# A change to a kernel

A Trainium2 kernel in raw Bass for eight cores. Each change is traced through the code before it is run; then its result is given, and at the end why.

## The inputs

From the reference program:

~~~python
kernel_name = 'mk_decoder_postln_d1_seqx_r8_ba1f30'
~~~

The reference program's inputs, by name, type and shape, before any split over the cores:

~~~text
x: float32 [32, 64, 512]
ctx_4096: float32 [32, 64, 512]
L0_attn_q_codes: int32 [512, 4096]
L0_attn_q_scales: float32 [4, 4096]
L0_attn_k_codes: int32 [512, 1024]
L0_attn_k_scales: float32 [4, 1024]
L0_attn_v_codes: int32 [512, 1024]
L0_attn_v_scales: float32 [4, 1024]
L0_attn_o_codes: int32 [4096, 512]
L0_attn_o_scales: float32 [32, 512]
L0_ffn_Wg: float32 [1376, 512]
L0_ffn_Wu: float32 [1376, 512]
L0_ffn_Wd: float32 [512, 1376]
L0_ffn_ag: float32 [1376]
L0_ffn_au: float32 [1376]
L0_ffn_ad: float32 [512]
~~~

## The kernel

This version passes the check below. Parts that the changes do not touch are left out, as marked.

~~~python
from contextlib import ExitStack
import numpy as np
import concourse.bass as bass
from concourse import mybir
F32 = mybir.dt.float32
F16 = mybir.dt.float16
BF16 = mybir.dt.bfloat16
ALU = mybir.AluOpType
ACT = mybir.ActivationFunctionType
AX = mybir.AxisListType
P = 128
CORES = 8
BATCH, SEQ, HID = 32, 64, 512
NH, NKV, HD = 32, 8, 128
REP = NH // NKV
SEQS = BATCH // CORES
TOK = SEQS * SEQ
TILES = TOK // P
KC = HID // P
BLOCKS = REP + 2
REST = KC - 1
K, V = 4, 5
QUERY = (0, 1, 2, 3)
S_ROWS_AT = K
BLOCK_W = KC * HD
QKV_W = BLOCKS * BLOCK_W
OUT_W = REP * HID
PIECE = 2
PIECES = BLOCKS // PIECE
PIECEWISE = 2
HALF = P // 2
RING = 3
WF_LOAD = 2
LOADED_AHEAD = 3
S_UNIT = 256.0
X_HALVES = (slice(0, KC // 2), slice(KC // 2, KC))
INTER = 1376
IC = -(-INTER // P)
IC_FIRST = 3
IC_LAST = 4
FFN_W = 2 * HID + HID
EPS = 1e-5
C_SCALE = float(SEQ) ** -0.5
# ... lines 44 to 85 left out
def decoder_layer(nc, w_qkv, w_out, s_qkv, s_out, s_parts, x_t, x_nat, ctx_nat, ctx_tr, w_ffn, a_gate, a_up, a_down,
                  table_d, mask_d, ident_d, out_d):
    steps = schedule()
    with ExitStack() as ctx:
        def sb(name, shape, dt):
            return ctx.enter_context(nc.sbuf_tensor(name, shape, dt))
        def pb(name, cols):
            return ctx.enter_context(nc.psum_tensor(name, [P, cols], F32))
        def sem(name):
            return ctx.enter_context(nc.semaphore(name))
# ... lines 96 to 107 left out
        xl = sb("xl", [P, KC, TOK], F16)
        table = sb("table", [P, 2, SEQ], F32)
        ident = sb("ident", [P, P], F32)
        identb = sb("identb", [P, P], BF16)
        mask32 = sb("mask32", [P, SEQ], F32)
        mask = sb("mask", [P, 8, SEQ], BF16)
        part = sb("part", [P, 3, 2, TOK], F32)
        q_all = sb("q_all", [P, 2, REP, TOK], F32)
        k_all = sb("k_all", [P, 2, TOK], F32)
        v_all = sb("v_all", [P, 2, TOK], F32)
        q_rot = sb("q_rot", [P, 2, 2, SEQS, 2, SEQ], F32)
        q_js = sb("q_js", [P, 2, SEQS, 2, SEQ], F32)
        q_sw = sb("q_sw", [P, 2, SEQS, 2, SEQ], F32)
        k_rot = sb("k_rot", [P, 2, TOK], F32)
        k_js = sb("k_js", [P, TOK], F32)
        k_sw = sb("k_sw", [P, TOK], F32)
        vt = sb("vt", [P, 2, TILES, HD], F32)
        top = sb("top", [P, 2, 8], F32)
        prob = sb("prob", [P, 2, 8, SEQ], F32)
        total = sb("total", [P, 2, 8], F32)
        inv = sb("inv", [P, 2, 8], F32)
        pn = sb("pn", [P, 2, 8, SEQ], F32)
        pt = sb("pt", [P, 2, TILES, REP * SEQ], F32)
        oh = sb("oh", [P, 2, TILES, REP, P], F16)
        ol = sb("ol", [P, 2, TILES, REP, P], F16)
        c32 = x32[:].rearrange("p k c -> p (k c)").rearrange("p (t f) -> p t f", t=TILES)
        ch = sb("ch", [P, TILES, HID], F16)
        cl = sb("cl", [P, TILES, HID], F16)
        ct = sb("ct", [P, KC, SEQS, SEQ], F32)
        late = s_rows[:].rearrange("p a m c -> p (a m c)")
        late32 = late.bitcast(F32)
# ... lines 139 to 145 left out
        spare = sb("spare", [P, 1], F32)
        negmax = sb("negmax", [P, 16], F32)
        csum = sb("csum", [P, 16], F32)
        cinv = sb("cinv", [P, 16], F32)
        cp = part[:].rearrange("p a c t -> p a (c t)")
        cth = sb("cth", [P, KC, SEQS, SEQ], F16)
        ctl = sb("ctl", [P, KC, SEQS, SEQ], F16)
        cph = late[:, 4 * TILES * HID:4 * TILES * HID + 3 * HID].rearrange("p (a f) -> p a f", a=3)
        cpl = late[:, 4 * TILES * HID + 3 * HID:4 * TILES * HID + 6 * HID].rearrange("p (a f) -> p a f", a=3)
# ... lines 155 to 160 left out
        au = sb("au", [P, IC], F32)
        ad = sb("ad", [P, HID], F32)
        gate, h32 = pn[:, 0].rearrange("p (a n) k -> p a (n k)", a=2), pn[:, 1].rearrange("p (a n) k -> p a (n k)", a=2)
        hh = sb("hh", [P, 2, TOK], F16)
        hl = sb("hl", [P, 2, TOK], F16)
        y = prob[:].rearrange("p a n k -> p a (n k)")
        r3, x3 = x1, r2
        ring = [pb(f"ring{i}", 512) for i in range(RING)]
        ps_s = pb("ps_s", 512)
        ps_p = pb("ps_p", 512)
        ps_o = pb("ps_o", 512)
        acc = [pb(f"acc{j}", HID) for j in range(TILES)]
        w_in = [[sem(f"w_in{g}_{i}") for i in range(PIECES if g < PIECEWISE else 1)] for g in range(NKV)]
        wo_in = [sem(f"wo_in{g}") for g in range(NKV)]
        s_in = [sem("s_in0"), sem("s_in1")]
        s_top_ready, s_split, s_sent = sem("s_top_ready"), sem("s_split"), sem("s_sent")
        wo_centered, wo_scaled, out_done = sem("wo_centered"), sem("wo_scaled"), sem("out_done")
        f_in = [sem(f"f_in{i}") for i in range(0, IC, WF_LOAD)]
        x_in = [sem("x_in0"), sem("x_in1")]
        res_in, const_in, scale_in, s32_in = sem("res_in"), sem("const_in"), sem("scale_in"), sem("s32_in")
        ctx_in, small_in = sem("ctx_in"), sem("small_in")
        consts, xh_ready, xl_ready, centered = sem("consts"), sem("xh_ready"), sem("xl_ready"), sem("centered")
        sums, act_scaled, dve_scaled = sem("sums"), sem("act_scaled"), sem("dve_scaled")
        q_rotated, q_crossed, q_final = sem("q_rotated"), sem("q_crossed"), sem("q_final")
        q_swapped = [sem("q_swapped0"), sem("q_swapped1")]
        k_rotated, k_swapped, k_final = sem("k_rotated"), sem("k_swapped"), sem("k_final")
        scores, top_ready, exp_ready = sem("scores"), sem("top_ready"), sem("exp_ready")
        inv_ready, pn_ready = sem("inv_ready"), sem("pn_ready")
        v_turned, v_ready, p_turned, pt_ready = sem("v_turned"), sem("v_ready"), sem("p_turned"), sem("pt_ready")
        values, oh_ready, ol_ready = sem("values"), sem("oh_ready"), sem("ol_ready")
        idle_ready, half_ready = sem("idle_ready"), sem("half_ready")
        ch_ready, cl_ready = sem("ch_ready"), sem("cl_ready")
        dve_step = sem("dve_step")
        x1h_ready, x1l_ready, cinv_ready = sem("x1h_ready"), sem("x1l_ready"), sem("cinv_ready")
        var_ready, rstd_ready, x1_ready = sem("var_ready"), sem("rstd_ready"), sem("x1_ready")
        c_scores, c_max, c_exp, c_turned = sem("c_scores"), sem("c_max"), sem("c_exp"), sem("c_turned")
        cph_ready, cpl_ready, c_values, un_ready = sem("cph_ready"), sem("cpl_ready"), sem("c_values"), sem("un_ready")
        cth_ready, ctl_ready, r2_ready = sem("cth_ready"), sem("ctl_ready"), sem("r2_ready")
        un_turned, x2_ready, x2_turned = sem("un_turned"), sem("x2_ready"), sem("x2_turned")
        x2h_ready, x2l_ready = sem("x2h_ready"), sem("x2l_ready")
        gu_done, gate_ready, h32_ready, hh_ready, hl_ready = (
            sem("gu_done"), sem("gate_ready"), sem("h32_ready"), sem("hh_ready"), sem("hl_ready"))
        down_done, y_ready, r3_ready = sem("down_done"), sem("y_ready"), sem("r3_ready")
        stats_ready, mean_ready = sem("stats_ready"), sem("mean_ready")
        x3_ready, out_sent = sem("x3_ready"), sem("out_sent")
        UNITS = SEQS * KC
        def unit(u):
            return u // (2 * KC), u // KC % 2, u % KC
        def rows_of(half):
            return slice(half * HALF, (half + 1) * HALF)
        c_bank = [bank[:] for bank in ring]
        t_bank = [ps_s[:], ps_p[:]]
        v_bank = [bank[:, 0:SEQ] for bank in acc]
        x_bank = ps_o[:]
        y_bank = [bank[:] for bank in acc]
        def o_bank(g, j):
            return ring[0] if g == NKV - 1 and j == 1 else ps_o
        x2_bank = [ring[2][:], acc[1][:]]
        g_bank = [bank[:, 0:TOK] for bank in ring]
        u_bank = [bank[:, 0:TOK] for bank in (ps_s, ps_p, ps_o)]
        ffn = [(ic, (j,)) for j in range(TILES) for ic in range(IC_FIRST)]
        ffn += [(ic, tuple(range(TILES))) for ic in range(IC_FIRST, IC - IC_LAST)]
        ffn += [(ic, (j,)) for j in range(TILES) for ic in range(IC - IC_LAST, IC)]
        def cols_of(tiles):
            return slice(tiles[0] * P, (tiles[-1] + 1) * P)
        def downs(n):
            return sum(len(tiles) for _, tiles in ffn[:n])
        def split_view(a):
            return a.rearrange("p h (t q) -> p h t q", t=TILES)
        def turned_view(bank):
            return bank[:].rearrange("p (t h q) -> p h t q", t=TILES, h=REP)
        def rotate(engine, out, par, pair, m):
            return engine.tensor_tensor(
                out.rearrange("p s h q -> p h s q"),
                q_all[:, par, 2 * pair:2 * pair + 2, :].rearrange("p h (s q) -> p h s q", s=SEQS),
                table[:, m, :].unsqueeze(1).unsqueeze(1).to_broadcast([P, 2, SEQS, SEQ]), ALU.mult)
        block = ctx.enter_context(nc.Block())
        @block.sync
        def _(sp):
            for arrived, ks in zip(x_in, X_HALVES):
                sp.dma_start(x32[:, ks, :], x_t[:, ks, :]).then_inc(arrived, 16)
            sp.wait_ge(s_split, 2)
            sp.dma_start(s_parts[0].rearrange("m g (h n) -> (g h) m n", h=REP), s16[:]).then_inc(s_sent, 16)
            for what, g, i in steps:
                if what == "project" and i == S_ROWS_AT:
                    if g == 0:
                        sp.wait_ge(s_sent, 16)
# ... lines 248 to 268 left out
        def _(pool):
            def load_qkv(g):
                width = QKV_W // len(w_in[g])
                for i, arrived in enumerate(w_in[g]):
                    cols = slice(i * width, (i + 1) * width)
                    pool.dma_start(w[:, g, cols], w_qkv[g, :, cols]).then_inc(arrived, 16)
            def load_out(g):
                pool.dma_start(wo[:, g, :], w_out[g]).then_inc(wo_in[g], 16)
            def load_ffn(n):
                part_of = slice(n * WF_LOAD, min(IC, (n + 1) * WF_LOAD))
                pool.wait_ge(sums, 2 * BLOCKS * (n + 1))
                pool.dma_start(wf[:, part_of, :], w_ffn[:, part_of, :]).then_inc(f_in[n], 16)
            load_qkv(0)
            for g in range(1, LOADED_AHEAD):
# ... lines 283 to 288 left out
            for what, g, i in steps:
                par = g % 2
                if what == "project":
                    if i == QUERY[0] and g + LOADED_AHEAD < NKV + 1:
                        if g + LOADED_AHEAD < NKV:
                            load_qkv(g + LOADED_AHEAD)
                        load_out(g + LOADED_AHEAD - 1)
                    if i in (QUERY[0], QUERY[2]) and 0 <= 2 * (g - 5) + i // 2 < len(f_in):
                        load_ffn(2 * (g - 5) + i // 2)
                elif what == "cross_q":
# ... lines 299 to 319 left out
            for n in range(3 * TILES):
                norm, j = n // TILES, n % TILES
                if n == TILES:
                    for u in range(UNITS):
                        pool.wait_ge(c_exp, u + 1)
                        nc.gpsimd.tensor_tensor(cinv[:, u:u + 1], csum[:, u:u + 1], minus_one[:],
                                                ALU.pow).then_inc(cinv_ready, 1)
# ... lines 327 to 331 left out
        def _(act):
# ... lines 333 to 345 left out
            for what, g, i in steps:
                par = g % 2
                if what == "project":
# ... lines 349 to 351 left out
                    act.wait_ge(sums, 2 * n + 1)
                    nc.scalar.activation(part[:, n % 3, 0, :], ring[2 * n % RING][:, 0:TOK], ACT.Copy,
                                         scale=sc_qkv[:, g, i, 0:1]).then_inc(act_scaled, 1)
                    if n == 3:
                        act.wait_ge(const_in, 48)
                        nc.scalar.activation(identb[:], ident[:], ACT.Copy)
                        nc.scalar.activation(mask[:], mask32[:].unsqueeze(1).to_broadcast([P, 8, SEQ]),
                                             ACT.Copy).then_inc(consts, 1)
                elif what == "finish_k" and g == NKV - 1:
                    act.wait_ge(ctx_in, 32)
                    nc.scalar.activation(ch[:], c32, ACT.Copy).then_inc(ch_ready, 1)
                    nc.scalar.activation(cth[:], ct[:], ACT.Copy).then_inc(cth_ready, 1)
                elif what == "exp":
# ... lines 365 to 367 left out
                    for n in range(4 * i, 4 * i + 4):
                        ins = nc.scalar.activation(prob[:, par, n, :], ps_s[:, n * SEQ:(n + 1) * SEQ], ACT.Exp,
                                                   bias=top[:, par, n:n + 1], scale=float(HD) ** -0.5,
                                                   accum_out=total[:, par, n:n + 1])
                    ins.then_inc(exp_ready, 1)
                elif what == "rotate_q":
                    act.wait_ge(q_crossed, 2 * g + i + 1)
                    if g >= 1:
                        act.wait_ge(q_final, 2 * (g - 1) + i + 1)
                    for upper, lower in ((0, HALF), (HALF, 0)):
                        nc.scalar.activation(q_sw[upper:upper + HALF, i], q_js[lower:lower + HALF, i],
                                             ACT.Copy).then_inc(q_swapped[i], 1)
                elif what == "finish_q" and i == 1:
                    act.wait_ge(k_rotated, g + 1)
                    if g >= 1:
# ... lines 383 to 391 left out
                                         ACT.Copy).then_inc(v_ready, 1)
                elif what == "transpose_p":
                    act.wait_ge(p_turned, g + 1)
                    if g >= 2:
                        act.wait_ge(values, 2 * (g - 1))
                    nc.scalar.activation(pt[:, par], ps_p[:].rearrange("p (t c) -> p t c", t=TILES),
                                         ACT.Copy).then_inc(pt_ready, 1)
                elif what == "split":
                    act.wait_ge(values, 2 * g + i + 1)
                    if g >= 2:
                        act.wait_ge(out_done, REP * (g - 1))
                    nc.scalar.activation(split_view(oh[:, par, i]), turned_view(o_bank(g, i)), ACT.Copy).then_inc(oh_ready, 1)
            def x1_high(j):
                act.wait_ge(x1_ready, j + 1)
                nc.scalar.activation(x1h[:, j, :], x1[:, j, :], ACT.Copy, scale=C_SCALE).then_inc(x1h_ready, 1)
            def x2_high(j):
                act.wait_ge(x2_turned, j + 1)
                nc.scalar.activation(x2h[:, :, j * P:(j + 1) * P], x2_bank[j].rearrange("p (k c) -> p k c", k=KC),
                                     ACT.Copy).then_inc(x2h_ready, 1)
            x1_high(0)
            for u in range(UNITS + 5):
                if u == 4:
                    x1_high(1)
                if 2 <= u < UNITS + 2:
                    v = u - 2
                    act.wait_ge(c_turned, v + 1)
                    if v >= 3:
                        act.wait_ge(c_values, v - 2)
                    nc.scalar.activation(cph[:, v % 3, :], t_bank[v % 2], ACT.Copy).then_inc(cph_ready, 1)
                if u < UNITS:
                    act.wait_ge(c_max, u + 1)
                    if u >= 3:
                        act.wait_ge(c_turned, u - 2)
                    nc.scalar.activation(cp[:, u % 3, :], c_bank[u % 3], ACT.Exp, bias=negmax[:, u:u + 1],
                                         accum_out=csum[:, u:u + 1]).then_inc(c_exp, 1)
                if u >= 5:
                    v = u - 5
                    j, half, n = unit(v)
                    act.wait_ge(c_values, v + 1)
                    act.wait_ge(cinv_ready, v + 1)
                    nc.scalar.activation(un[:, j, n, rows_of(half)], v_bank[v % 2], ACT.Copy,
                                         scale=cinv[:, v:v + 1]).then_inc(un_ready, 1)
                if u == UNITS + 3:
                    x2_high(0)
            nc.scalar.activation(spare[:], minus_half[:], ACT.Silu)
            act.wait_ge(small_in, 48)
            for n in range(len(ffn) + 1):
                if n < len(ffn):
                    ic, tiles = ffn[n]
                    act.wait_ge(gu_done, 2 * n + 1)
                    if n >= 2:
                        act.wait_ge(h32_ready, n - 1)
                    nc.scalar.activation(gate[:, n % 2, cols_of(tiles)], g_bank[n % 3][:, cols_of(tiles)], ACT.Silu,
                                         scale=ag[:, ic:ic + 1]).then_inc(gate_ready, 1)
                if n >= 1:
                    cols, par = cols_of(ffn[n - 1][1]), (n - 1) % 2
                    act.wait_ge(h32_ready, n)
                    if n >= 3:
                        act.wait_ge(down_done, downs(n - 2))
                    nc.scalar.activation(hh[:, par, cols], h32[:, par, cols], ACT.Copy).then_inc(hh_ready, 1)
                if n == IC_FIRST - 1:
                    x2_high(1)
        @block.vector
        def _(dve):
            count = [0]
            def step(ins):
                count[0] += 1
                ins.then_inc(dve_step, 1)
                dve.wait_ge(dve_step, count[0])
            def center(g, i):
                dve.wait_ge(w_in[g][i % len(w_in[g])], 16)
                cols = slice(i * PIECE * BLOCK_W, (i + 1) * PIECE * BLOCK_W)
                nc.vector.tensor_scalar(w[:, g, cols], w[:, g, cols], -8.0, None,
                                        ALU.add).then_inc(centered, 1)
            nc.vector.memset(idle, 0.0).then_inc(idle_ready, 1)
            for n, ks in enumerate(X_HALVES):
                dve.wait_ge(xh_ready, n + 1)
                nc.vector.tensor_tensor(xl[:, ks, :], x32[:, ks, :], xh[:, ks, :], ALU.subtract).then_inc(xl_ready, 1)
                center(0, n)
            for i in range(len(X_HALVES), PIECES):
                center(0, i)
            dve.wait_ge(scale_in, 16)
            for what, g, i in steps:
                par = g % 2
                if what == "project":
# ... lines 477 to 489 left out
                    for c in range(1, KC):
                        if c == KC // 2:
                            dve.wait_ge(sums, 2 * n + 2)
                        if c > 1:
                            dve.wait_ge(dve_scaled, REST * n + c - 1)
                        bank = ring[(2 * n + c // 2) % RING]
                        nc.vector.scalar_tensor_tensor(
                            out if c == KC - 1 else part[:, n % 3, 0, :], bank[:, c % 2 * TOK:(c % 2 + 1) * TOK],
                            sc_qkv[:, g, i, c:c + 1], part[:, n % 3, 0, :], ALU.mult, ALU.add
                        ).then_inc(dve_scaled, 1)
                elif what == "scale_out":
                    codes, parity = wo[:, g, :], g % 2
                    if i == 0:
                        dve.wait_ge(wo_in[g], 16)
                        nc.vector.tensor_scalar(codes, codes, -8.0, None, ALU.add).then_inc(wo_centered, 1)
                    elif i == 1:
                        dve.wait_ge(wo_centered, g + 1)
                        dve.wait_ge(s_in[parity], 16 * (g // 2 + 1))
                        if g >= 2:
                            dve.wait_ge(out_done, REP * (g - 1))
                        nc.vector.tensor_tensor(wo_low[:, parity, :], codes, s_rows[:, parity, 1, :],
                                                ALU.mult).then_inc(wo_scaled, 1)
                    else:
                        dve.wait_ge(wo_scaled, 2 * g + 1)
                        nc.vector.tensor_tensor(codes, codes, s_rows[:, parity, 0, :], ALU.mult).then_inc(wo_scaled, 1)
                elif what == "center":
                    center(g, i)
                elif what == "rotate_k":
# ... lines 518 to 522 left out
                    for m, out in ((1, k_js[:]), (0, k_rot[:, par])):
                        ins = nc.vector.tensor_tensor(
                            out.rearrange("p (s q) -> p s q", s=SEQS), k_all[:, par].rearrange("p (s q) -> p s q", s=SEQS),
                            table[:, m, :].unsqueeze(1).to_broadcast([P, SEQS, SEQ]), ALU.mult)
                    ins.then_inc(k_rotated, 1)
                elif what == "rotate_q":
                    dve.wait_ge(dve_scaled, REST * (BLOCKS * g + QUERY[2 * i + 1] + 1))
                    if g == 0:
                        dve.wait_ge(const_in, 48)
                    if g >= 2:
                        dve.wait_ge(scores, g - 1)
                    rotate(nc.vector, q_rot[:, par, i], par, i, 0).then_inc(q_rotated, 1)
                elif what == "finish_k":
                    dve.wait_ge(k_rotated, g + 1)
                    dve.wait_ge(k_swapped, 2 * (g + 1))
                    nc.vector.tensor_tensor(k_rot[:, par], k_rot[:, par], k_sw[:], ALU.add).then_inc(k_final, 1)
                elif what == "top":
                    dve.wait_ge(scores, g + 1)
                    if g >= 2:
                        dve.wait_ge(exp_ready, 2 * g - 2)
                    nc.vector.tensor_reduce(top[:, par], ps_s[:].rearrange("p (n k) -> p n k", n=8), AX.X, ALU.max,
                                            negate=True).then_inc(top_ready, 1)
                    dve.wait_ge(top_ready, 2 * g + 1)
                    nc.vector.tensor_scalar(top[:, par], top[:, par], float(HD) ** -0.5, None,
                                            ALU.mult).then_inc(top_ready, 1)
                elif what == "normalise":
                    dve.wait_ge(exp_ready, 2 * g + 2)
                    if g >= 2:
                        dve.wait_ge(pn_ready, g - 1)
                    nc.vector.reciprocal(inv[:, par], total[:, par]).then_inc(inv_ready, 1)
                elif what == "split":
                    dve.wait_ge(oh_ready, 2 * g + i + 1)
                    nc.vector.tensor_tensor(split_view(ol[:, par, i]), turned_view(o_bank(g, i)), split_view(oh[:, par, i]),
                                            ALU.subtract).then_inc(ol_ready, 1)
            def bn_stats(norm, j, src):
                return nc.vector.bn_stats(stats[:, norm, j, :], src)
            def mean_and_variance(norm, j):
                return nc.vector.bn_aggr(meanvar[:, norm, j, :], stats[:, norm, j, :])
            def variance(norm, j, src):
                step(bn_stats(norm, j, src))
                step(mean_and_variance(norm, j))
                add_eps(norm, j)
            def add_eps(norm, j):
                nc.vector.tensor_scalar(meanvar[:, norm, j, 1:2], meanvar[:, norm, j, 1:2], EPS, None,
                                        ALU.add).then_inc(var_ready, 1)
            def normalise(norm, j, dst, src):
                dve.wait_ge(var_ready, norm * TILES + j + 1)
                dve.wait_ge(rstd_ready, norm * TILES + j + 1)
                return nc.vector.tensor_scalar(dst, src, meanvar[:, norm, j, 0:1], rstd[:, norm, j:j + 1],
                                               ALU.subtract, ALU.mult)
            def residual1(j):
                dve.wait_ge(out_done, REP * (NKV - 1) + 2 * j + 2)
                return nc.vector.scalar_tensor_tensor(r2[:, j, :], acc[j][:], 1.0 / S_UNIT, r2[:, j, :], ALU.mult, ALU.add)
            def x1_low(j):
                dve.wait_ge(x1h_ready, j + 1)
                dve.wait_ge(x1_ready, j + 1)
                nc.vector.scalar_tensor_tensor(x1l[:, j, :], x1[:, j, :], C_SCALE, x1h[:, j, :], ALU.mult,
                                               ALU.subtract).then_inc(x1l_ready, 1)
            dve.wait_ge(res_in, 16)
            step(residual1(0))
            variance(0, 0, r2[:, 0, :])
            step(residual1(1))
            normalise(0, 0, x1[:, 0, :], r2[:, 0, :]).then_inc(x1_ready, 1)
            bn_stats(0, 1, r2[:, 1, :]).then_inc(stats_ready, 1)
            x1_low(0)
            dve.wait_ge(stats_ready, 1)
            step(mean_and_variance(0, 1))
            add_eps(0, 1)
            def residual2(j):
                dve.wait_ge(un_turned, j + 1)
                nc.vector.tensor_tensor(r2[:, j, :], x_bank, x1[:, j, :], ALU.add).then_inc(r2_ready, 1)
            def x2_low(j):
                dve.wait_ge(x2h_ready, j + 1)
                cols = slice(j * P, (j + 1) * P)
                nc.vector.tensor_tensor(x2l[:, :, cols], x2_bank[j].rearrange("p (k c) -> p k c", k=KC),
                                        x2h[:, :, cols], ALU.subtract).then_inc(x2l_ready, 1)
            for u in range(UNITS + 2):
                if u < UNITS:
                    dve.wait_ge(c_scores, u + 1)
                    nc.vector.tensor_reduce(negmax[:, u:u + 1], c_bank[u % 3], AX.X, ALU.max,
                                            negate=True).then_inc(c_max, 1)
                if 2 <= u < UNITS + 2:
                    v = u - 2
                    dve.wait_ge(cph_ready, v + 1)
                    nc.vector.tensor_tensor(cpl[:, v % 3, :], t_bank[v % 2], cph[:, v % 3, :],
                                            ALU.subtract).then_inc(cpl_ready, 1)
                if u == 2:
                    normalise(0, 1, x1[:, 1, :], r2[:, 1, :]).then_inc(x1_ready, 1)
                if u == 5:
                    x1_low(1)
                if u == UNITS - 2:
                    residual2(0)
                if u == UNITS - 1:
                    dve.wait_ge(r2_ready, 1)
                    variance(1, 0, r2[:, 0, :])
                if u == UNITS:
                    normalise(1, 0, x2[:, 0, :], r2[:, 0, :]).then_inc(x2_ready, 1)
            x2_low(0)
            residual2(1)
            dve.wait_ge(r2_ready, 2)
            variance(1, 1, r2[:, 1, :])
            dve.wait_ge(small_in, 48)
            def scaled_down(j):
                dve.wait_ge(down_done, downs(len(ffn) - IC_LAST * (TILES - 1 - j)))
                nc.vector.tensor_tensor(y[:, j, :], y_bank[j], ad[:], ALU.mult).then_inc(y_ready, 1)
            def last_sum(j):
                dve.wait_ge(y_ready, j + 1)
                nc.vector.tensor_tensor(r3[:, j, :], y[:, j, :], x2[:, j, :], ALU.add).then_inc(r3_ready, 1)
            for n in range(len(ffn) + 1):
                if n < len(ffn):
                    ic, tiles = ffn[n]
                    cols = cols_of(tiles)
                    dve.wait_ge(gu_done, 2 * n + 2)
                    dve.wait_ge(gate_ready, n + 1)
                    if n >= 2:
                        dve.wait_ge(hl_ready, n - 1)
                    nc.vector.scalar_tensor_tensor(h32[:, n % 2, cols], u_bank[n % 3][:, cols], au[:, ic:ic + 1],
                                                   gate[:, n % 2, cols], ALU.mult, ALU.mult).then_inc(h32_ready, 1)
                if n >= 1:
                    cols, par = cols_of(ffn[n - 1][1]), (n - 1) % 2
                    dve.wait_ge(hh_ready, n)
                    nc.vector.tensor_tensor(hl[:, par, cols], h32[:, par, cols], hh[:, par, cols],
                                            ALU.subtract).then_inc(hl_ready, 1)
                if n == 0:
# ... lines 647 to 663 left out
            for j in range(TILES):
                normalise(2, j, x3[:, j, :], r3[:, j, :]).then_inc(x3_ready, 1)
        @block.tensor
        def _(pe):
            def free_bank(n):
                if n >= RING:
                    before = n - RING
                    pe.wait_ge(dve_scaled, before // 2 * REST + (1, REST)[before % 2])
            def hold_clock(a, bank, count):
                for _ in range(count):
                    nc.tensor.matmul(bank[:], a[:, 0:P], a, start=True, stop=True)
            pe.wait_ge(idle_ready, 1)
            hold_clock(idle, ps_o, 11)
            for what, g, i in steps:
                par = g % 2
                if what == "project":
                    pe.wait_ge(centered, PIECES * g + i // PIECE + 1)
                    for c in range(KC):
                        unit_n = 2 * (BLOCKS * g + i) + c // 2
                        if c % 2 == 0:
                            free_bank(unit_n)
                            pe.wait_ge(xl_ready, c // 2 + 1)
                        out = ring[unit_n % RING][:, c % 2 * TOK:(c % 2 + 1) * TOK]
                        lhs = w[:, g, i * BLOCK_W + c * HD:i * BLOCK_W + (c + 1) * HD]
                        nc.tensor.matmul(out, lhs, xh[:, c, :], start=True, stop=False)
                        m = nc.tensor.matmul(out, lhs, xl[:, c, :], start=False, stop=True)
                        if c % 2 == 1:
                            m.then_inc(sums, 1)
                elif what == "hold":
                    if g == 0:
                        hold_clock(idle, ps_o, i)
                    else:
                        free_bank(2 * BLOCKS * NKV + 1)
                        hold_clock(idle, ring[1], i)
                elif what == "output":
                    j, first = i // 2, i % 2 * 2
                    pe.wait_ge(wo_scaled, 2 * g + 2)
                    pe.wait_ge(ol_ready, 2 * g + j + 1)
                    for h in range(first, first + 2):
                        cols = slice(h * HID, (h + 1) * HID)
                        high, low = wo[:, g, cols], wo_low[:, par, cols]
                        begin, end = g == 0 and h == 0, g == NKV - 1 and h == REP - 1
                        nc.tensor.matmul(acc[j][:], oh[:, par, j, h, :], high, start=begin, stop=False)
                        nc.tensor.matmul(acc[j][:], oh[:, par, j, h, :], low, start=False, stop=False)
                        ins = nc.tensor.matmul(acc[j][:], ol[:, par, j, h, :], high, start=False, stop=end)
                    ins.then_inc(out_done, 1)
                elif what == "scores":
                    if g == 0:
# ... lines 712 to 715 left out
                    pe.wait_ge(q_final, 2 * g + 2)
                    nc.tensor.matmul(ps_s[:], identb[:], mask[:].rearrange("p n k -> p (n k)"), start=True, stop=False)
                    for s in range(SEQS):
                        for pair in range(2):
                            n = (s // 2) * 4 + pair * 2 + s % 2
                            ins = nc.tensor.matmul(
                                ps_s[:, n * SEQ:(n + 1) * SEQ], q_rot[:, par, pair, s].rearrange("p h q -> p (h q)"),
                                k_rot[:, par, s * SEQ:(s + 1) * SEQ], start=False, stop=(s == SEQS - 1 and pair == 1))
                    ins.then_inc(scores, 1)
                elif what == "transpose_v":
                    pe.wait_ge(dve_scaled, REST * (BLOCKS * g + V + 1))
# ... lines 727 to 729 left out
                    for t in range(TILES):
                        ins = nc.tensor.transpose(ps_s[:, t * P:(t + 1) * P], v_all[:, par, t * P:(t + 1) * P], ident[:])
                    ins.then_inc(v_turned, 1)
                elif what == "transpose_p":
                    pe.wait_ge(pn_ready, g + 1)
                    if g >= 1:
                        pe.wait_ge(pt_ready, g)
                    for n in range(4):
                        ins = nc.tensor.transpose(ps_p[:, n * P:(n + 1) * P],
                                                  pn[:, par, 2 * n:2 * n + 2, :].rearrange("p b k -> p (b k)"), ident[:])
                    ins.then_inc(p_turned, 1)
                elif what == "values":
                    pe.wait_ge(pt_ready, g + 1)
                    pe.wait_ge(v_ready, g + 1)
                    if o_bank(g, i) is ring[0]:
                        free_bank(2 * BLOCKS * NKV)
                    elif 2 * g + i >= 1:
                        pe.wait_ge(ol_ready, 2 * g + i)
                    for t in range(TILES):
                        ins = nc.tensor.matmul(o_bank(g, i)[:, t * TOK:(t + 1) * TOK], vt[rows_of(i), par, t, :],
                                               pt[rows_of(i), par, t, :], start=True, stop=True)
                    ins.then_inc(values, 1)
            hold_clock(idle, ps_o, 9)
            pe.wait_ge(ctx_in, 32)
            pe.wait_ge(cl_ready, 1)
            pe.wait_ge(ctl_ready, 1)
            def turn_x2(j):
                if j == 1:
                    pe.wait_ge(un_ready, UNITS)
                pe.wait_ge(x2_ready, j + 1)
                for k in range(KC):
                    ins = nc.tensor.transpose(x2_bank[j][:, k * P:(k + 1) * P], x2[:, j, k * P:(k + 1) * P], ident[:])
                ins.then_inc(x2_turned, 1)
            for u in range(UNITS + 7):
                if u < UNITS:
                    j, half, n = unit(u)
                    pe.wait_ge(x1h_ready, j + 1)
                    if u >= 3:
                        pe.wait_ge(c_exp, u - 2)
                    part_of = slice(n * P, (n + 1) * P)
                    for q, (left, right) in enumerate(((ch, x1h), (cl, x1h), (ch, x1l))):
                        if right is x1l:
                            pe.wait_ge(x1l_ready, j + 1)
                        ins = nc.tensor.matmul(c_bank[u % 3], left[rows_of(half), j, part_of], right[rows_of(half), j, :],
                                               start=(q == 0), stop=(q == 2))
                    ins.then_inc(c_scores, 1)
                if 2 <= u < UNITS + 2:
                    v = u - 2
                    pe.wait_ge(c_exp, v + 1)
                    if v >= 2:
                        pe.wait_ge(cpl_ready, v - 1)
                    for k in range(KC):
                        ins = nc.tensor.transpose(t_bank[v % 2][:, k * P:(k + 1) * P], cp[:, v % 3, k * P:(k + 1) * P],
                                                  ident[:])
                    ins.then_inc(c_turned, 1)
                if 5 <= u < UNITS + 5:
                    v = u - 5
                    j, half, n = unit(v)
                    pe.wait_ge(cpl_ready, v + 1)
                    pe.wait_ge(x1_ready, TILES)
                    if v >= 2:
                        pe.wait_ge(un_ready, v - 1)
                    for k in range(KC):
                        rows = slice(k * P, (k + 1) * P)
                        passes = ((cph, cth), (cph, ctl), (cpl, cth))
                        for q, (left, right) in enumerate(passes):
                            ins = nc.tensor.matmul(v_bank[v % 2], left[:, v % 3, rows], right[:, k, 2 * j + half, :],
                                                   start=(k == 0 and q == 0), stop=(k == KC - 1 and q == 2))
                    ins.then_inc(c_values, 1)
                if 7 <= u and unit(u - 7)[1] == 1:
                    j, half, n = unit(u - 7)
                    pe.wait_ge(un_ready, u - 6)
                    if j == 1 and n == 0:
                        pe.wait_ge(r2_ready, 1)
                    ins = nc.tensor.transpose(x_bank[:, n * P:(n + 1) * P], un[:, j, n, :], ident[:])
                    if n == KC - 1:
                        ins.then_inc(un_turned, 1)
                if u == UNITS + 3:
                    turn_x2(0)
            def gate_up(n, ic, m, cols):
                out = (g_bank, u_bank)[m][n % 3]
                for k in range(KC):
                    lhs = wf[:, ic, m * HID + k * P:m * HID + (k + 1) * P]
                    nc.tensor.matmul(out[:, cols], lhs, x2h[:, k, cols], start=(k == 0), stop=False)
                    ins = nc.tensor.matmul(out[:, cols], lhs, x2l[:, k, cols], start=False, stop=(k == KC - 1))
                return ins
            def down(n):
                ic, tiles = ffn[n]
                pe.wait_ge(hl_ready, n + 1)
                for j in tiles:
                    wd = wf[:, ic, 2 * HID:3 * HID]
                    nc.tensor.matmul(y_bank[j], hh[:, n % 2, cols_of((j,))], wd, start=(ic == 0), stop=False)
                    nc.tensor.matmul(y_bank[j], hl[:, n % 2, cols_of((j,))], wd, start=False,
                                     stop=(ic == IC - 1)).then_inc(down_done, 1)
            pe.wait_ge(cpl_ready, UNITS)
            for n in range(len(ffn) + 2):
                if n == IC_FIRST:
# ... lines 827 to 838 left out
                if n == IC_FIRST - 1:
                    turn_x2(1)
                if n >= 2 and n != IC_FIRST:
                    down(n - 2)
def rotary_tables():
    inv_freq = (1.0 / 10000.0 ** (np.arange(0, HD, 2, dtype=np.float32) / np.float32(HD))).astype(np.float32)
    f = (np.arange(SEQ, dtype=np.float32)[None, :] * inv_freq[:, None]).astype(np.float64)
    return np.stack([np.concatenate([np.cos(f), np.cos(f)]), np.concatenate([np.sin(f), -np.sin(f)])],
                    axis=1).astype(np.float32)
def causal_mask():
    q, k = (np.arange(P) % SEQ)[:, None], np.arange(SEQ)[None, :]
    return np.where(k <= q, 0.0, -1e30).astype(np.float32)
EVEN_ODD = np.concatenate([np.arange(0, HD, 2), np.arange(1, HD, 2)])
def blocks_of(q, k, v):
    n = q.shape[0]
    q = q.reshape(n, NKV, REP, HD)[..., EVEN_ODD]
    k = k.reshape(n, NKV, 1, HD)[..., EVEN_ODD]
    blocks = [None] * BLOCKS
    blocks[K], blocks[V] = k, v.reshape(n, NKV, 1, HD)
    for head, i in enumerate(QUERY):
        blocks[i] = q[:, :, head:head + 1]
    return np.concatenate(blocks, axis=2)
def lay_out_qkv(q, k, v):
    return blocks_of(q, k, v).reshape(KC, P, NKV, BLOCKS, HD).transpose(2, 1, 3, 0, 4).reshape(NKV, P, QKV_W)
def lay_out_ffn(wg, wu, wd):
    def rows(a):
        filled = np.zeros((IC * P, HID), a.dtype)
        filled[:INTER] = a
        return filled.reshape(IC, P, HID)
    gate, up = (rows(a).reshape(IC, P, KC, P).transpose(0, 3, 2, 1).reshape(IC, P, HID) for a in (wg, wu))
    return np.concatenate([gate, up, rows(wd.T)], axis=2).transpose(1, 0, 2)
def by_chunk(a):
    filled = np.zeros(IC * P, a.dtype)
    filled[:INTER] = a
    return filled.reshape(IC, P).T
def kernel(x, ctx_4096, L0_attn_q_codes, L0_attn_q_scales, L0_attn_k_codes, L0_attn_k_scales,
# ... lines 875 to 893 left out
    for core in range(CORES):
# ... lines 895 to 902 left out
    for name, a in {**shared, **own[0]}.items():
        args[name] = nc.dram_tensor(f"in_{name}", a.shape, mybir.dt.from_np(a.dtype), kind="ExternalInput").ap()
# ... lines 905 to 911 left out
    args["s_parts"] = nc.dram_tensor("s_parts", (1, 2, NKV, OUT_W), F16, kind="Internal").ap()
    args["out_d"] = nc.dram_tensor("out_0", (TILES, P, HID), F32, kind="ExternalOutput").ap()
# ... lines 914 to 918 left out
~~~

## The check

Each version is built for the chip and then run in the instruction-level simulator with its race detector on. The run must end, and the outputs must be finite and agree with the reference within bounds. A version can fail by a data race, a semaphore race, a deadlock, NaN or inf, wrong values, a read of memory that it has not written, or a refusal by the build. The simulator fills memory that was never written with NaN and refuses most reads of bytes that still belong to an earlier tile.

## Change 1, to the kernel above

~~~diff
--- before.py
+++ after.py
@@ -191,6 +191,7 @@
         idle_ready, half_ready = sem("idle_ready"), sem("half_ready")
         ch_ready, cl_ready = sem("ch_ready"), sem("cl_ready")
         dve_step = sem("dve_step")
+        residual_ready = sem("residual_ready")
         x1h_ready, x1l_ready, cinv_ready = sem("x1h_ready"), sem("x1l_ready"), sem("cinv_ready")
         var_ready, rstd_ready, x1_ready = sem("var_ready"), sem("rstd_ready"), sem("x1_ready")
         c_scores, c_max, c_exp, c_turned = sem("c_scores"), sem("c_max"), sem("c_exp"), sem("c_turned")
@@ -205,12 +206,12 @@
         x3_ready, out_sent = sem("x3_ready"), sem("out_sent")
         UNITS = SEQS * KC
         def unit(u):
-            return u // (2 * KC), u // KC % 2, u % KC
+            return u // (2 * KC), u % 2, u // 2 % KC
         def rows_of(half):
             return slice(half * HALF, (half + 1) * HALF)
-        c_bank = [bank[:] for bank in ring]
+        c_bank = [bank[:] for bank in ring] + [acc[1][:]]
         t_bank = [ps_s[:], ps_p[:]]
-        v_bank = [bank[:, 0:SEQ] for bank in acc]
+        v_bank = [acc[0][:, n * SEQ:(n + 1) * SEQ] for n in range(2)]
         x_bank = ps_o[:]
         y_bank = [bank[:] for bank in acc]
         def o_bank(g, j):
@@ -422,7 +423,7 @@
                     act.wait_ge(c_max, u + 1)
                     if u >= 3:
                         act.wait_ge(c_turned, u - 2)
-                    nc.scalar.activation(cp[:, u % 3, :], c_bank[u % 3], ACT.Exp, bias=negmax[:, u:u + 1],
+                    nc.scalar.activation(cp[:, u % 3, :], c_bank[u % 4], ACT.Exp, bias=negmax[:, u:u + 1],
                                          accum_out=csum[:, u:u + 1]).then_inc(c_exp, 1)
                 if u >= 5:
                     v = u - 5
@@ -579,9 +580,11 @@
                 nc.vector.scalar_tensor_tensor(x1l[:, j, :], x1[:, j, :], C_SCALE, x1h[:, j, :], ALU.mult,
                                                ALU.subtract).then_inc(x1l_ready, 1)
             dve.wait_ge(res_in, 16)
-            step(residual1(0))
+            residual1(0).then_inc(residual_ready, 1)
+            dve.wait_ge(residual_ready, 1)
             variance(0, 0, r2[:, 0, :])
-            step(residual1(1))
+            residual1(1).then_inc(residual_ready, 1)
+            dve.wait_ge(residual_ready, TILES)
             normalise(0, 0, x1[:, 0, :], r2[:, 0, :]).then_inc(x1_ready, 1)
             bn_stats(0, 1, r2[:, 1, :]).then_inc(stats_ready, 1)
             x1_low(0)
@@ -599,7 +602,7 @@
             for u in range(UNITS + 2):
                 if u < UNITS:
                     dve.wait_ge(c_scores, u + 1)
-                    nc.vector.tensor_reduce(negmax[:, u:u + 1], c_bank[u % 3], AX.X, ALU.max,
+                    nc.vector.tensor_reduce(negmax[:, u:u + 1], c_bank[u % 4], AX.X, ALU.max,
                                             negate=True).then_inc(c_max, 1)
                 if 2 <= u < UNITS + 2:
                     v = u - 2
@@ -761,18 +764,22 @@
                     ins = nc.tensor.transpose(x2_bank[j][:, k * P:(k + 1) * P], x2[:, j, k * P:(k + 1) * P], ident[:])
                 ins.then_inc(x2_turned, 1)
             for u in range(UNITS + 7):
-                if u < UNITS:
-                    j, half, n = unit(u)
+                if u < UNITS and u % 2 == 0:
+                    j, _, n = unit(u)
                     pe.wait_ge(x1h_ready, j + 1)
-                    if u >= 3:
+                    if u == 2:
+                        pe.wait_ge(residual_ready, TILES)
+                    if u >= 4:
                         pe.wait_ge(c_exp, u - 2)
                     part_of = slice(n * P, (n + 1) * P)
                     for q, (left, right) in enumerate(((ch, x1h), (cl, x1h), (ch, x1l))):
                         if right is x1l:
                             pe.wait_ge(x1l_ready, j + 1)
-                        ins = nc.tensor.matmul(c_bank[u % 3], left[rows_of(half), j, part_of], right[rows_of(half), j, :],
-                                               start=(q == 0), stop=(q == 2))
-                    ins.then_inc(c_scores, 1)
+                        for half in range(2):
+                            ins = nc.tensor.matmul(c_bank[(u + half) % 4], left[rows_of(half), j, part_of],
+                                                   right[rows_of(half), j, :], start=(q == 0), stop=(q == 2))
+                            if q == 2:
+                                ins.then_inc(c_scores, 1)
                 if 2 <= u < UNITS + 2:
                     v = u - 2
                     pe.wait_ge(c_exp, v + 1)
~~~

### Trace

1. The diff, in order.
 - New semaphore `residual_ready`.
 - `unit(u)` becomes `u // 8, u % 2, u // 2 % 4`, so the half alternates fastest. It feeds the scores, values and turn matmuls on PE and the `un` copy on ACT.
 - `c_bank` gains a fourth entry, `acc[1]`.
 - `v_bank` becomes columns 0:64 and 64:128 of `acc[0]`. It was one slice in each of `acc[0]` and `acc[1]`.
 - The ACT `Exp` and the DVE `tensor_reduce` read `c_bank[u % 4]`.
 - `residual1(0)` and `residual1(1)` increment `residual_ready` in place of `step`.
 - PE scores run on even u only, two units at a time with halves interleaved, behind new waits.

2. Does the new `unit` keep data and destinations paired? Unit 0 is (0,0,0), unit 1 (0,1,0), unit 7 (0,1,3), unit 8 (1,0,0), unit 15 (1,1,3). Values read `right[:, k, 2 * j + half, :]`, and ACT writes `un[:, j, n, rows_of(half)]` with the same function. The turn runs for odd v=u-7 after `un_ready >= u-6`, which is v+1. At v=1 both halves of `un[:,0,0]` exist. `un_turned` rises at v=7 and v=15. This holds.

3. Are the score counts right? At u=0 the loop writes `c_bank[0]` and `c_bank[1]`; each half's q=2 matmul increments `c_scores`, half 0 first. That gives 1, 2, matching `c_scores >= u + 1`. At u=14 the values are 15 and 16, in banks 2 and 3. TensorE matmuls complete in program order, so the count names the right unit.

4. Do the two halves collide on PE? Rows 0:64 and 64:128 are different row tiles, which the Trainium skill's PSUM page forbids in one bank at the same time. The pair lands in banks 0/1 or 2/3: ring0/ring1 or ring2/acc[1]. These differ, so no clash arises. Each bank's group has its own start at q=0.

5. Is a score bank reused too early? At u=4, `c_exp >= 2` covers units 0 and 1, the old users of banks 0 and 1. At u=14, `c_exp >= 12` covers units 10 and 11. The DVE maximum precedes its exp through `c_max`. At u=2, bank 3 is `acc[1]`, last read by `residual1(1)`; `residual_ready >= TILES` is 2 and follows that read. Closed by that wait.

6. Does `residual_ready` behave? Both increments come from DVE, with a DVE wait for 1 between them. PE only asks for 2. The internal `step` count loses two calls and two increments together, so `dve_step` stays consistent in the printed code.

7. Can the reordered waits lock? At u=8, PE needs `x1h_ready >= 2` and `x1l_ready >= 2`. `normalise(0, 1)` is issued in DVE trip 2, `x1_high(1)` in ACT trip 4, `x1_low(1)` in DVE trip 5, which needs only units up to 5. At u=14, PE needs `c_exp >= 12`, then 13 for the transposes, both from ACT trips up to 12. It then turns v=7 and lets DVE's `residual2(0)` go. At u=16, v=9 asks `r2_ready >= 1`, which that call supplies. No cycle appears in the printed lines.

8. Do later users of the banks hold? `turn_x2(0)` writes `ring[2]` after PE has seen `c_exp` at 16, past unit 14. `turn_x2(1)` writes `acc[1]` after `un_ready >= UNITS`, and unit 15's exp is past too. `y_bank[0]` is `acc[0]`; `down(0)` follows `turn_x2(1)` at n=2, so all 16 `un` reads are over. Lines 827 to 838 are left out; the diff does not touch them.

9. Is the first use of `acc[0]` safe? Values v=0 at u=5 wait `x1_ready >= TILES`, after both residual reads. Accumulation: each group's start clears the bank's bits, but the previous group is finished and its data stays. Values are not damaged by the flags.

10. Is ACT's read of one `v_bank` slice ordered with PE's write of the other? PE for values v:
 `pe.wait_ge(cpl_ready, v + 1)`, `pe.wait_ge(un_ready, v - 1)`.
 The latter covers copies up to unit v-2. The copy of unit v-1 waits `c_values >= v`, which values v-1 supplies. For v=1: PE at u=6 writes `acc[0][:, 64:128]` with no `un_ready` wait at all (v<2), while ACT trip 5 reads `acc[0][:, 0:64]` once `c_values` is 1. For v=8: PE waits `un_ready >= 7`, unit 6's copy; unit 7's copy of columns 64:128 may be running while PE writes columns 0:64. For v=15 the same with `un_ready >= 14`.

11. Could another PE wait supply the missing order? At u=v+5 the transposes wait `c_exp >= v+4`. That increment is in ACT trip v+3. The copy of unit v-1 sits in ACT trip v+4, after `Exp` v+4. For v=8: PE has seen exp 11; copy 7 follows exp 12. Even scores wait only for `c_exp >= u-2`, 11 at u=13 if it were even, which is weaker. `cpl_ready >= 9` rests on `cph` 8, made in ACT trip 10. The turn waits at u-1 ask at most `un_ready >= v-1`. Nothing covers copy v-1.

12. Does disjointness of columns save it? Both touch bank `acc[0]` over all 128 partitions. The PSUM page states that a TensorE write against a ScalarE read on one bank and quadrant raises the collision even at disjoint columns, and that safety is by bank, not address. Before the change, v-1 and v were in `acc[0]` and `acc[1]`, so waiting two units back sufficed. Now it does not. Timing makes the overlap plausible: after exp v+3 the PE has four transposes before values v, and ACT has a 512-column copy and a 512-column exp before copy v-1.

13. Weighing: the score-bank rotation, the residual semaphore and the unit order hold. The one fault found is the shared bank `acc[0]`, first met between ACT's copy of unit 0 and PE's values of unit 1, and repeated for every pair. The ordering is missing in the code; actual overlap depends on timing. A bank conflict is the forecast; the remaining doubt is whether the detector counts disjoint columns that happen not to overlap in time.

Verdict before the run: it fails with a data race (chance of passing: 21 in 100).

### Result

The version failed with a data race.

~~~text
PsumBankConflict: PSUM bank conflict (core 0): Activation READ(acc0) and the earlier PE WRITE(acc0) both use PSUM bank 6, partitions 0-31, and nothing orders them: the earlier instruction is PE instruction #832 and engine Activation is only synchronized with PE instructions through #810.
Prior Instruction I-3190 :  PE Matmult out=[dt.float32@acc0_set+64:[[512, 128], [1, 64]]] in=[dt.float16@cth_set+832:[[1024, 128], [1, 64]], dt.float16@s_rows_set+6528:[[8192, 128], [1, 128]]] start_tensor_calc=False stop_tensor_calc=True tile_size=(128, 128) tile_position=(0, 0)  update:S[c_values]++1
Current Instruction I-767 : ACT Activation wait:S[cinv_ready]>=1 out=[dt.float32@pt_set:[[1024, 128], [1, 64]]] in=[dt.float32@acc0_set:[[512, 128], [1, 64]], 0, dt.float32@cinv_set:[[16, 128], [1, 1]], 0] func=ActivationFunctionType.Copy  update:S[un_ready]++1
~~~

## Trying a fix

Step 10 found it. The offset `acc0_set+64`, the operand at `cth_set+832` and `c_values` mark PE #832 as unit 1's last matmul; the ACT read waiting for `cinv_ready` 1 is unit 0's copy. The shared `v_bank` bank needs `un_ready >= v`; no bank is free to separate the slices.

~~~diff
--- before.py
+++ after.py
@@ -795,6 +795,6 @@
                     pe.wait_ge(cpl_ready, v + 1)
                     pe.wait_ge(x1_ready, TILES)
-                    if v >= 2:
-                        pe.wait_ge(un_ready, v - 1)
+                    if v >= 1:
+                        pe.wait_ge(un_ready, v)
                     for k in range(KC):
                         rows = slice(k * P, (k + 1) * P)
~~~

Values v now start only after copy v-1 has finished, so bank `acc[0]` never has two users. The risk is a lock: copy v-1 sits in ACT trip v+4 and needs `c_values` v, scores up to unit v+4 and transposes up to unit v+2, all issued by PE trip v+4, before values v in trip v+5. Score banks and `y_bank` keep their waits. A hidden fault at a left-out line is the remaining doubt. Chance of passing: 90 in 100.

The patched version passed the check.

The run confirms that making values v wait for ACT's copy v-1 closes the conflict without a deadlock; the patched version was not run on a chip. The patch cures the fault and keeps the four score banks, the new unit order and the paired scores. It gives up the overlap of ACT's copy v-1 with PE's values v. Restoring one value bank per parity would mend it too, but would take `acc[1]` from the scores.

## Why change 1 failed

PSUM is shared by bank and quadrant, not by columns: the Trainium skill's PSUM page says that a PE write overlapping an ACT read there raises an error even at disjoint columns, so on a chip the fault is real whenever the two overlap in time. Before the change, neighbouring units used `acc[0]` and `acc[1]`, so waiting for the copy two units back, a bank's previous user, was enough.

The trace in hindsight. Step 10 decided it, with v=1 against the copy of unit 0, exactly the reported pair. Step 12 supplied the bank rule.

Step 11 is false in its general form: "At u=v+5 the transposes wait `c_exp >= v+4`". Transposes stop at u=17, so this holds only up to v=12; for v=13 to 15 there are none. Step 12's account of the work after exp v+3 has a like limit: its four transposes exist only up to v=12, and the exp before copy v-1, of unit v+4, only up to v=11. Neither alters the finding.

The result settles the doubt in step 13: the detector counts disjoint columns of one bank. The pass of the patched version bears out steps 5 and 7 on the score banks and the reordered waits. Step 8 left lines 827 to 838 unseen; the finding does not rest on them.

To carry over. When PSUM buffers that alternate between two banks are packed into one bank and lie in the same quadrants, recheck every wait that reaches two units back: the neighbour's write and the other engine's read of the unit just before now need to be ordered, here the write after the read, disjoint columns or not.
